# A change to a kernel

A Trainium2 kernel in raw Bass. Each change is traced through the code before it is run; then its result is given, and at the end why.

## The inputs

From the reference program:

~~~python
kernel_name = 'mk_adaln_d2_jaxref_r4_e0c72a'
~~~

The reference program's inputs, by name, type and shape:

~~~text
L0_attn_x: float32 [2, 2048, 256]
L0_attn_W_kv_down: float32 [256, 128]
L0_attn_W_k_up: float32 [128, 256]
L0_attn_W_v_up: float32 [128, 256]
L0_attn_W_q: float32 [256, 256]
L0_attn_W_q_rope: float32 [256, 32]
L0_attn_W_k_rope: float32 [128, 32]
L0_attn_W_o: float32 [256, 256]
L0_ffn_gate_w: float32 [256, 8]
L0_ffn_gate_b: float32 [8]
L0_ffn_w1: float32 [8, 256, 256]
L0_ffn_b1: float32 [8, 256]
L0_ffn_w2: float32 [8, 256, 256]
L0_ffn_b2: float32 [8, 256]
L0_ffn_w3: float32 [8, 256, 256]
L0_ffn_b3: float32 [8, 256]
L0_c: float32 [2, 256]
L0_wmod: float32 [256, 1536]
L1_attn_W_A: float32 [16, 256]
L1_attn_W_V: float32 [256, 256]
L1_attn_W_O: float32 [256, 256]
L1_attn_b_O: float32 [256]
L1_ffn_W_r: float32 [256, 256]
L1_ffn_W_k: float32 [256, 256]
L1_ffn_W_v: float32 [256, 256]
L1_ffn_mu_r: float32 [256]
L1_ffn_mu_k: float32 [256]
L1_c: float32 [2, 256]
L1_wmod: float32 [256, 1536]
~~~

## The kernel

This version passes the check below. Parts that the changes do not touch are left out, as marked.

~~~python
from contextlib import ExitStack
import numpy as np
import concourse.bass as bass
from concourse import mybir
ALU = mybir.AluOpType
ACT = mybir.ActivationFunctionType
AX = mybir.AxisListType
F32 = mybir.dt.float32
F16 = mybir.dt.float16
BF16 = mybir.dt.bfloat16
P = 128
NB = 2
T = 2048
C = 256
KT = C // P
CH = 512
TPC = CH // P
NCH = T // CH
NT = T // P
NH, HD, DR, DC = 16, 16, 32, 128
HG = 4
NG = NH // HG
E = 8
# ... lines 24 to 29 stand in the diff
    def __init__(self, inputs, out):
        self.i, self.out = inputs, out
class Chain:
    def __init__(self, eng, sem):
        self.eng, self.sem, self.base, self.n = eng, sem, 0, 0
    def at(self, base):
        self.base, self.n = base, 0
    def link(self, ins):
        ins.then_inc(self.sem, 1)
        self.n += 1
        self.eng.wait_ge(self.sem, self.base + self.n)
def backwards(ap):
    (pstep, pn), (step, n) = ap.ap
    return bass.AP(ap.tensor, ap.offset + (P - 1) * step, [[pstep, pn], [P * step, n // P], [-step, P]])
def ln_rows(dve, chain, x, tile0, hn, ln, b, it):
    for t in range(TPC):
        ins = dve.bn_stats(ln.st[:, t, :], x[:, tile0 + t, :])
    chain.link(ins)
    dve.memset(ln.gap[:, :], 0.0)
    for t in range(TPC):
        ins = dve.bn_aggr(ln.mv[:, t, :], ln.st[:, t, :])
    ins.then_inc(ln.var_ready[b], 1)
    dve.wait_ge(ln.root_ready[b], it + 1)
    chain.link(dve.reciprocal(ln.rs[:, :], ln.sd[:, :]))
    for t in range(TPC):
        ins = dve.tensor_scalar(hn[:, t, :], x[:, tile0 + t, :], ln.mv[:, t, 0:1], ln.rs[:, t:t + 1],
                                ALU.subtract, ALU.mult)
# ... lines 57 to 60 left out
class LayerNorm:
    def __init__(self, sb, sem):
        self.gap = sb("gap", [1, 1])
        self.st = sb("st", [P, TPC, 6])
        self.mv = sb("mv", [P, TPC, 2])
        self.sd = sb("sd", [P, TPC])
        self.rs = sb("rs", [P, TPC])
# ... lines 68 to 70 left out
def phase_setup(nc, g):
    with ExitStack() as c:
        def sb(n, s, d=F32):
            return c.enter_context(nc.sbuf_tensor("su_" + n, s, d))
        sems = []
        def sem(n):
            sems.append(nc.alloc_semaphore(n))
            return sems[-1]
# ... lines 79 to 85 left out
        wo0 = sb("wo0", [P, NG, C])
# ... lines 87 to 98 left out
        ps = g.ps
# ... lines 100 to 102 left out
        def _(sp):
# ... lines 104 to 111 left out
        def _(act):
# ... lines 113 to 120 left out
        def _(dve):
            ch = Chain(dve, s_chain)
# ... lines 123 to 128 left out
            ch.link(dve.tensor_scalar(ec[:, :, :, :], ec[:, :, :, :], 1.0, None, ALU.add))
            ch.link(dve.reciprocal(sc[:, :, :, :], ec[:, :, :, :]))
            dve.tensor_tensor(sc[:, :, :, :], sc[:, :, :, :], cT[:, :, :, :], ALU.mult).then_inc(s_silu, 1)
            dve.wait_ge(s_mod, 1)
            colp = ps[:, 0, 0:2 * 4 * KT * NB].rearrange("p (l j k b) -> p l j k b", l=2, j=4, k=KT)
            for j in range(4):
                dve.tensor_scalar(g.mod[:, :, j, :, :], colp[:, :, j, :, :], float(j % 2), None, ALU.add)
            for l in range(2):
                for b in range(NB):
                    n = l * NB + b
                    dve.wait_ge(s_gate, n + 1)
                    ch.link(dve.tensor_copy(craw[:, l, b, :, :], ps[:, 1 + n, :].rearrange("p (j c) -> p j c", j=2)))
            ch.link(dve.scalar_tensor_tensor(gabs[:, :, :, :, :], craw[:, :, :, :, :], -1.0, craw[:, :, :, :, :],
                                             ALU.mult, ALU.max))
            ch.link(dve.tensor_scalar(gabs[:, :, :, :, :], gabs[:, :, :, :, :], 0.25, None, ALU.max))
            ch.link(dve.tensor_scalar(gsgn[:, :, :, :, :], craw[:, :, :, :, :], 0.0, 2.0, ALU.is_ge, ALU.mult))
            ch.link(dve.scalar_tensor_tensor(craw[:, :, :, :, :], gsgn[:, :, :, :, :], -1.0, gabs[:, :, :, :, :],
                                             ALU.add, ALU.mult))
            for b in range(NB):
                for k in range(NG):
                    dve.tensor_tensor(g.wog[:, b, k, :], wo0[:, k, :], craw[:, 0, b, 0, :], ALU.mult)
                for k in range(KT):
                    dve.tensor_tensor(g.wo1g[:, b, k, :], wo1[:, k, :], craw[:, 1, b, 0, :], ALU.mult)
                    dve.tensor_tensor(g.wv1g[:, b, k, :], wv1[:, k, :], craw[:, 1, b, 1, :], ALU.mult)
                dve.tensor_tensor(g.bo1g[:, b, :], bo1[:, :], craw[0:1, 1, b, 0, :], ALU.mult)
                dve.tensor_copy(g.gb0[:, b, :], craw[0:E, 0, b, 1, :])
        @block.tensor
        def _(pe):
            pe.wait_ge(s_silu, 1)
            for l in range(2):
                for j, chunk in enumerate((SA, CA, SB, CB)):
# ... lines 160 to 166 left out
            for l in range(2):
                for b in range(NB):
                    for j, chunk in enumerate((GA, GB)):
# ... lines 170 to 177 left out
def phase_project(nc, g):
    with ExitStack() as c:
        def sb(n, s, d=F32):
            return c.enter_context(nc.sbuf_tensor("pj_" + n, s, d))
        sems = []
        def sem(n):
            sems.append(nc.alloc_semaphore("pj_" + n))
            return sems[-1]
        ps = g.ps
# ... lines 187 to 193 left out
        hn = sb("hn", [P, NB, TPC, C])
# ... lines 195 to 202 left out
        va = sb("va", [P, NB, TPC, NH, 32])
        w_ld = sem("w_ld")
        ln = LayerNorm(sb, sem)
        chain_s = sem("chain")
# ... lines 207 to 221 left out
        def slot(b, name):
            n = b * NO + OUTS.index(name)
# ... lines 224 to 228 left out
        def _(pool):
# ... lines 230 to 233 left out
        def _(sp):
# ... lines 235 to 242 left out
            with sp.Fori(0, NCH) as it:
                for b in range(NB):
                    cols = bass.ds(b * T + it * CH, CH)
                    sp.wait_ge(rope_ready[b], 2 * it + 3)
                    sp.dma_start(g.d_qrh[:, cols], roth[0:32, b, 0, :]).then_inc(stored[b], 16)
                    sp.dma_start(g.d_krh[:, cols], roth[0:32, b, 1, :]).then_inc(stored[b], 16)
                    sp.wait_ge(hi_ready[b], 4 * it + 5)
                    sp.wait_ge(lo_ready[b], 4 * it + 5)
                    for n, (dh, dl) in enumerate(((g.d_qh, g.d_ql), (g.d_kh, g.d_kl))):
# ... lines 252 to 255 left out
                    sp.dma_start(g.d_va[:, bass.ds(b * NT + it * TPC, TPC), :],
                                 va[:, b].rearrange("p t h d -> p t (h d)")).then_inc(stored[b], 16)
            for b in range(NB):
                sp.wait_ge(stored[b], 16 * NST * NCH + 1)
        @block.vector
        def _(dve):
            ch = Chain(dve, chain_s)
# ... lines 263 to 265 left out
            with dve.Fori(0, NCH) as it:
                for b in range(NB):
                    ch.at((it * NB + b) * links)
                    dve.wait_ge(tr_done[b], 2 * it + 1)
                    ln_rows(dve, ch, g.x, b * NT + it * TPC, hn[:, b], ln, b, it).then_inc(hn_ready[b], 1)
# ... lines 271 to 276 left out
                    def rope(name, n):
                        bk, _, o = slot(b, name)
                        dve.wait_ge(out_ready, it * NB * NO + o + 1)
                        dve.tensor_tensor(rc[:, :], ps[0:64, 2 + bk, :], cs[0:64, cols], ALU.mult)
                        ins = dve.tensor_tensor(rsn[:, :], ps[64:128, 2 + bk, :], cs[64:128, cols], ALU.mult)
                        ch.link(ins)
                        ch.link(dve.tensor_tensor(rot[:, :], rc[:, :], rsn[:, :], ALU.add))
                        ch.link(dve.tensor_copy(roth[:, b, n, :], rot[:, :]))
                        r0, r1 = (0, 32) if n == 0 else (32, 0)
                        dst = g.bq if n == 0 else g.bk
                        dve.tensor_tensor(dst[r0:r0 + 32, b, cols], rot[r0:r0 + 32, :], roth[r0:r0 + 32, b, n, :],
                                          ALU.subtract)
                        dve.tensor_copy(dst[r1:r1 + 32, b, cols], roth[r1:r1 + 32, b, n, :]).then_inc(rope_ready[b], 1)
                    low("q0", 0, 0, 0)
                    low("q1", 0, 1, 1)
                    rope("qr", 0)
                    rope("kr", 1)
# ... lines 294 to 296 left out
        def _(act):
            act.wait_ge(init_done, 3)
            with act.Fori(0, NCH) as it:
                for b in range(NB):
# ... lines 301 to 305 left out
                    def ready(name):
                        bk, _, o = slot(b, name)
                        act.wait_ge(out_ready, it * NB * NO + o + 1)
                        return ps[:, 2 + bk, :]
                    act.activation(ckv[:, b, :], ready("ckv"), ACT.Copy).then_inc(ckv_ready[b], 1)
                    act.wait_ge(stored[b], 16 * NST * it + 1)
                    act.activation(hi[:, b, 0, 0, :], ready("q0"), ACT.Copy).then_inc(hi_ready[b], 1)
                    act.activation(hi[:, b, 0, 1, :], ready("q1"), ACT.Copy).then_inc(hi_ready[b], 1)
                    act.activation(hi[:, b, 1, 0, :], ready("k0"), ACT.Copy).then_inc(hi_ready[b], 1)
                    act.activation(hi[:, b, 1, 1, :], ready("k1"), ACT.Copy).then_inc(hi_ready[b], 1)
                    for j, name in enumerate(("v0", "v1")):
                        act.activation(va[:, b, 2 * j:2 * j + 2, :, 0:HD].rearrange("p t h d -> p (t h) d"),
                                       ready(name).rearrange("p (n d) -> p n d", d=HD),
                                       ACT.Copy).then_inc(va_ready[b], 1)
        @block.tensor
        def _(pe):
            pe.wait_ge(w_ld, 16 * 7)
            with pe.Fori(0, NCH) as it:
                for b in range(NB):
                    pe.wait_ge(hn_ready[b], it + 1)
                    for k in range(KT):
                        pe.wait_ge(ht_ready[1 - b], 2 * it + 2 * b + 1)
                        for t in range(TPC):
                            ins = pe.transpose(ps[:, k, t * P:(t + 1) * P], hn[:, b, t, k * P:(k + 1) * P], g.ident[:, :])
                        ins.then_inc(tr_done[b], 1)
                    def freed(name):
                        bk, turn, _ = slot(b, name)
                        for s, v in readers(bk, turn):
                            pe.wait_ge(s, v + 1)
                    def readers(bk, turn):
# ... lines 336 to 346 left out
                        if name in ("q0", "q1", "k0", "k1"):
                            k = ("q0", "q1", "k0", "k1").index(name)
# ... lines 349 to 351 left out
                    def product(name, pairs):
                        freed(name)
                        bk, _, _ = slot(b, name)
                        for n, (w, m) in enumerate(pairs):
# ... lines 356 to 364 left out
                    product("k0", [(wku[:, 0:P], ckv[:, b, :])])
                    product("k1", [(wku[:, P:C], ckv[:, b, :])])
                    for j, name in enumerate(("v0", "v1")):
                        freed(name)
                        bk, _, _ = slot(b, name)
                        for t in range(2):
                            tok = (2 * j + t) * P
                            ins = pe.matmul(ps[:, 2 + bk, t * C:(t + 1) * C], ckv[:, b, tok:tok + P], wvu[:, :],
                                            start=True, stop=True)
                        ins.then_inc(out_ready, 1)
    nc.clear_and_free_semaphores(sems)
    nc.all_engine_barrier()
def attn_steps():
    return [(qc, kb) for qc in reversed(range(NCH)) for kb in range(TPC * (qc + 1))]
def max_items():
    return [(h, qb, j) for qb in range(NT) for h in range(HG) for j in range(qb // TPC + 1)]
# ... lines 381 to 387 stand in the diff
        return range(NI * (s - M0) // (M_END - M0), NI * (s + 1 - M0) // (M_END - M0))
    chunk_end = {}
# ... lines 390 to 402 stand in the diff
        def sem(n):
            return c.enter_context(nc.semaphore("at_" + n))
        ps = g.ps
        sq = sb("sq", [P, NB, HG, T], F16)
        sk = sb("sk", [P, NB, HG, T], F16)
        vl = sb("vl", [P, NB, NT, HG * 32])
        pr = sb("pr", [P, 2, 2, 2, CH])
        mx = sb("mx", [P, HG, NT, NCH])
        mm = sb("mm", [P, NB, P])
# ... lines 412 to 422 stand in the diff
        mm_init, mm_ready, mt_ready = sem("mm_init"), sem("mm_ready"), sem("mt_ready")
        small_free = sem("small_free")
        sc_ready = [sem(f"sc_ready{f}") for f in range(2)]
        exp_done = [sem(f"exp_done{f}") for f in range(2)]
        pv_done = [sem(f"pv_done{f}") for f in range(2)]
        on_ready, w_ready = sem("on_ready"), sem("w_ready")
        O, SMALL, MAXB = 4, 5, 6
        NLD = 7
# ... lines 431 to 459 stand in the diff
                def heads(d):
                    return d[rows, cols].rearrange("(h d) n -> d h n", d=HD)
                if not (isinstance(grp, int) and grp == 0):
                    sp.wait_ge(pv_done[(NS - 1) % 2], (index(grp - 1, b) + 1) * (NS // 2) + 1)
                for dst, src in ((sq[0:16, b], g.d_qh), (sk[0:16, b], g.d_kh), (sq[48:64, b], g.d_ql),
                                 (sk[48:64, b], g.d_kh), (sq[64:80, b], g.d_qh), (sk[64:80, b], g.d_kl)):
                    sp.dma_start(dst, heads(src)).then_inc(ld[b], 16)
                sp.dma_start(vl[:, b], g.d_va[:, b * NT:(b + 1) * NT, bass.ds(grp * (HG * 32), HG * 32)])\
                  .then_inc(ld[b], 16)
            def shift(grp, b, use):
# ... lines 470 to 480 stand in the diff
                shift(grp + 1, 0, after(grp, 1))
                load(grp + 1, 1)
            shift(NG - 1, 1, after(NG - 1, 0))
        @block.tensor
        def _(pe):
            def maxima(v, grp, b, i):
                h, qb, j = ITEMS[i]
                lo, hi_ = j * CH, min(j * CH + CH, (qb + 1) * P)
                bank = MAXB + i % 2
                if not (isinstance(v, int) and v * NI + i - 1 <= 0):
                    pe.wait_ge(mx_done, v * NI + i - 1)
                diag = hi_ == (qb + 1) * P
                ins = pe.matmul(ps[:, bank, 0:hi_ - lo], sq[0:127, b, h, qb * P:(qb + 1) * P], sk[0:127, b, h, lo:hi_],
                                start=True, stop=not diag)
                if diag:
                    ins = pe.matmul(ps[:, bank, hi_ - lo - P:hi_ - lo], g.identb[:, :], masks[:, 1, :],
                                    start=False, stop=True)
                ins.then_inc(mx_ready, 1)
            def turn_maxima(v, b, use):
                pe.wait_ge(mm_ready, v + 1)
# ... lines 501 to 514 stand in the diff
                    t = kb - TPC * qc
                    off = max(t, 0) * P
                    q = slice(qc * CH + off, (qc + 1) * CH)
                    k = slice(kb * P, (kb + 1) * P)
                    f = h // 2
                    if h % 2 == 0:
                        pe.wait_ge(exp_done[f], u * NS + n + 1)
                    ins = pe.matmul(ps[:, h, off:CH], sk[:, b, h, k], sq[:, b, h, q], start=True, stop=False)
                    ins = pe.matmul(ps[:, h, off:CH], g.bk[:, b, k], g.bq[:, b, q], start=False, stop=t < 0)
                    if t >= 0:
# ... lines 525 to 544 stand in the diff
                        if items:
                            maxima(u + 1, *nxt, items.pop(0))
                        if s < NS:
# ... lines 548 to 570 stand in the diff
                    off = max(kb - TPC * qc, 0) * P
                    act.wait_ge(pv_done[n % 2], u * (NS // 2) + n // 2 + 1)
                    for f in range(2):
# ... lines 574 to 583 stand in the diff
                h, qb, j = ITEMS[i]
                width = min(CH, (qb + 1) * P - j * CH)
                dve.wait_ge(mx_ready, v * NI + i + 1)
                dve.tensor_reduce(mx[:, h, qb, j:j + 1], ps[:, MAXB + i % 2, 0:width], AX.X, ALU.max)\
                   .then_inc(mx_done, 1)
            def final(v, b):
                dve.wait_ge(mx_done, v * NI + NI)
                dst = mm[:, b, 0:HG * NT].rearrange("p (h t) -> p h t", h=HG)
                for a in range(NCH):
                    tq = slice(a * TPC, (a + 1) * TPC)
                    ins = dve.tensor_reduce(dst[:, :, tq], mx[:, :, tq, 0:a + 1], AX.X, ALU.max)
                ins.then_inc(mm_ready, 1)
            def negate(v, b):
                dve.wait_ge(mt_ready, v + 1)
                dve.tensor_scalar(mr[:, b, :], ps[0:HG * NT, SMALL, 0:P], -1.0 / SHIFT_UNIT, None, ALU.mult)\
                   .then_inc(small_free, 1)
            for i in range(NI):
# ... lines 601 to 632 stand in the diff
    with ExitStack() as c:
        def sb(n, s, d=F32):
            return c.enter_context(nc.sbuf_tensor("ro_" + n, s, d))
        def sem(n):
            return c.enter_context(nc.semaphore("ro_" + n))
        ps = g.ps
        hn = sb("hn", [P, NB, TPC, C])
        gw = sb("gw", [P, KT, E])
        gbias = sb("gbias", [E, 1])
        before = sb("before", [P, E, E])
        lg = sb("lg", [E, NB, T])
        nmax = sb("nmax", [E, NB])
        gsum = sb("gsum", [E, NB])
        grec = sb("grec", [E, NB])
        pn = sb("pn", [P, NB * NT, E])
        wins = sb("wins", [P, NB * NT, E, E])
# ... lines 649 to 651 left out
        w_ld, chain_s = sem("w_ld"), sem("chain")
# ... lines 653 to 663 left out
        def _(sp):
# ... lines 665 to 668 left out
            sp.dma_start(before[:, :, :], g.i["before"]).then_inc(w_ld, 16)
# ... lines 670 to 673 left out
        def _(dve):
            ch = Chain(dve, chain_s)
            with dve.Fori(0, NCH) as it:
                for b in range(NB):
                    ch.at((it * NB + b) * LN_LINKS)
                    dve.wait_ge(tr_done[b], 2 * it + 1)
                    ln_rows(dve, ch, g.x, b * NT + it * TPC, hn[:, b], ln, b, it).then_inc(hn_ready[b], 1)
            ch.at(NCH * NB * LN_LINKS)
            dve.wait_ge(w_ld, 48)
            for b in range(NB):
                dve.wait_ge(lg_ready[b], NCH + 1)
# ... lines 685 to 687 left out
            ch.link(dve.reciprocal(grec[:, :], gsum[:, :]))
            for b in range(NB):
                dve.tensor_scalar(lg[:, b, :], lg[:, b, :], grec[:, b:b + 1], None, ALU.mult).then_inc(pr_ready, 1)
            dve.wait_ge(pt_done, 1)
            ch.link(dve.tensor_copy(pn[:, :, :], ps[:, 0, 0:NB * NT * E].rearrange("p (t e) -> p t e", e=E)))
# ... lines 693 to 696 left out
            ch.link(dve.tensor_tensor(ties[:, :, :, :], other, mine, ALU.is_equal))
            ch.link(dve.tensor_tensor(ties[:, :, :, :], ties[:, :, :, :],
                                      before[:, :, :].unsqueeze(1).to_broadcast(shape), ALU.mult))
            ch.link(dve.tensor_tensor(wins[:, :, :, :], wins[:, :, :, :], ties[:, :, :, :], ALU.add))
            ch.link(dve.tensor_reduce(rank[:, :, :], wins[:, :, :, :], AX.X, ALU.add))
            dve.tensor_scalar(pn[:, :, :], rank[:, :, :], 2.0, None, ALU.is_lt).then_inc(ind_ready, 1)
            dve.wait_ge(it_ready, NB * NCH)
            dve.tensor_tensor(wt[:, :, :], lg[:, :, :], g.chosen[:, :, :], ALU.mult).then_inc(wt_ready, 1)
        @block.scalar
        def _(act):
            act.wait_ge(w_ld, 48)
            with act.Fori(0, NCH) as it:
# ... lines 709 to 722 left out
            for n in range(NB * NCH):
                act.wait_ge(it_done, n + 1)
                act.activation(g.chosen[:, n // NCH, (n % NCH) * CH:(n % NCH + 1) * CH], ps[0:E, 1 + n % 4, :],
                               ACT.Copy).then_inc(it_ready, 1)
        @block.tensor
        def _(pe):
            pe.wait_ge(w_ld, 48)
            with pe.Fori(0, NCH) as it:
                for b in range(NB):
                    pe.wait_ge(hn_ready[b], it + 1)
                    for k in range(KT):
                        pe.wait_ge(ht_ready[1 - b], 2 * it + 2 * b + 1)
                        for t in range(TPC):
# ... lines 736 to 750 left out
            for n in range(NB * NCH):
                if n >= 4:
                    pe.wait_ge(it_ready, n - 3)
                for t in range(TPC):
                    ins = pe.transpose(ps[0:E, 1 + n % 4, t * P:(t + 1) * P], pn[:, n * TPC + t, :], g.ident[:, :])
                ins.then_inc(it_done, 1)
def phase_experts(nc, g):
    with ExitStack() as c:
        def sb(n, s, d=F32):
            return c.enter_context(nc.sbuf_tensor("ex_" + n, s, d))
        def sem(n):
            return c.enter_context(nc.semaphore("ex_" + n))
        ps = g.ps
# ... lines 764 to 769 left out
        vacc = sb("vacc", [P, 2, KT, NB * NCH])
        vt = sb("vt", [P, E, KT])
        vtk = sb("vtk", [P, KT, E])
        vg = sb("vg", [E, NB, C])
        NC_ = NB * NCH
# ... lines 775 to 781 left out
        chain_s, v_tr, v_ready, o_ready, x_done = (sem("chain"), sem("v_tr"), sem("v_ready"), sem("o_ready"),
                                                   sem("x_done"))
        SEQ = [(l, s - l) for s in range(NBODY + 2) for l in range(3) if 0 <= s - l < NBODY]
        PAIR = {key: n % 4 for n, key in enumerate(SEQ)}
# ... lines 786 to 788 left out
        def _(sp):
            for s in (*vt_done, *act_h, *dve_h, dve_y, act_v):
                sp.sem_inc(s, 1)
            with sp.Fori(0, E // 2) as it:
                for p in range(2):
                    e = it * 2 + p
                    sp.wait_ge(vt_done[p], it + 1)
                    for l, src in enumerate((g.i["w1"], g.i["w2"], g.i["w3"])):
# ... lines 797 to 802 left out
        def _(pe):
            with pe.Fori(0, E // 2) as it:
                for n, (l, cc) in enumerate(SEQ):
# ... lines 806 to 813 left out
                    for m in range(3):
                        if left[m] is None:
# ... lines 816 to 831 left out
            for n in range(NB * NT // 2):
# ... lines 833 to 836 left out
                for t in range(2):
                    tt = 2 * n + t - b * NT
                    ins = pe.matmul(ps[:, 1 + n % 4, t * C:(t + 1) * C], g.chosen[:, b, tt * P:(tt + 1) * P], vg[:, b, :],
# ... lines 840 to 842 left out
        def _(act):
# ... lines 844 to 862 left out
        def _(dve):
            ch = Chain(dve, chain_s)
            with dve.Fori(0, E // 2) as it:
                for s in range(NBODY + 4):
                    for l, h in ((0, h1), (1, h2)):
                        cc = s - l
                        if 0 <= cc < NBODY:
                            dve.wait_ge(ready[l], it * NBODY + cc + 1)
                            dve.tensor_scalar(h[:, cc % 2, 1, :], ps[:, 2 * PAIR[l, cc] + 1, :],
                                              bias[:, cc // NC_, l, 1:2], 0.0, ALU.add, ALU.max).then_inc(dve_h[l], 1)
                    cc = s - 2
                    if 0 <= cc < NBODY:
# ... lines 875 to 877 left out
                        for o in range(KT):
                            ins = dve.scalar_tensor_tensor(h3[:, cc % 2, o, :], ps[:, 2 * PAIR[2, cc] + o, :],
                                                           bias[:, p, 2, o:o + 1], wb[:, p, chunk * CH:(chunk + 1) * CH],
                                                           ALU.add, ALU.mult)
                        ins.then_inc(dve_y, 1)
                    cc = s - 4
                    if 0 <= cc < NBODY and cc % NC_ == NC_ - 1:
                        p = cc // NC_
                        dve.wait_ge(act_v, it * NBODY + cc + 2)
                        dve.tensor_reduce(vt[:, bass.ds(it * 2 + p, 1), :].rearrange("p e k -> p (e k)"),
                                          vacc[:, p], AX.X, ALU.add).then_inc(vt_done[p], 1)
# ... lines 889 to 891 left out
            for b in range(NB):
                dve.tensor_tensor(vg[:, b, :], ps[0:E, 0, 0:C], g.gb0[:, b, :], ALU.mult).then_inc(v_ready, 1)
            for n in range(NB * NT // 2):
                dve.wait_ge(o_ready, n + 1)
                xs = g.x[:, 2 * n:2 * n + 2, :]
                dve.tensor_tensor(xs, xs, ps[:, 1 + n % 4, :].rearrange("p (t c) -> p t c", t=2), ALU.add)\
                   .then_inc(x_done, 1)
def phase_mix(nc, g):
    with ExitStack() as c:
        def sb(n, s, d=F32):
            return c.enter_context(nc.sbuf_tensor("mi_" + n, s, d))
        def sem(n):
            return c.enter_context(nc.semaphore("mi_" + n))
        ps = g.ps
        hn = sb("hn", [P, NB, TPC, C])
# ... lines 907 to 915 left out
        w_ld, chain_s = sem("w_ld"), sem("chain")
# ... lines 917 to 931 left out
        def _(pool):
            pool.memset(zero[:, :, :], 0.0).then_inc(zn_ready, 1)
        @block.sync
        def _(sp):
# ... lines 936 to 951 left out
        def _(dve):
            ch = Chain(dve, chain_s)
            with dve.Fori(0, NCH) as it:
                for b in range(NB):
                    ch.at((it * NB + b) * LN_LINKS)
                    dve.wait_ge(tr_done[b], 2 * it + 1)
                    ln_rows(dve, ch, g.x, b * NT + it * TPC, hn[:, b], ln, b, it).then_inc(hn_ready[b], 1)
                    for j in range(2):
                        dve.wait_ge(v_done[b], 2 * it + j + 1)
                        dve.tensor_copy(vn[:, bass.ds(b * NT + it * TPC + 2 * j, 2), :],
                                        ps[:, 4 + 2 * b + j, :].rearrange("p (t c) -> p t c", t=2)).then_inc(v_ready[b], 1)
            ch.at(NCH * NB * LN_LINKS)
            for b in range(NB):
                dve.wait_ge(z_ready[b], NCH + 1)
# ... lines 966 to 968 left out
            ch.link(dve.reciprocal(zrec[:, :], zsum[:, :]))
            for b in range(NB):
                dve.tensor_scalar(z[:, b, :], z[:, b, :], zrec[:, b:b + 1], None, ALU.mult).then_inc(zn_ready, 1)
# ... lines 972 to 979 left out
        def _(act):
            with act.Fori(0, NCH) as it:
                for b in range(NB):
# ... lines 983 to 989 left out
                    act.activation(z[:, b, bass.ds(it * CH, CH)].rearrange("h (t n) -> h t n", n=P),
                                   backwards(ps[0:NH, 2 + b, :]), ACT.Copy,
# ... lines 992 to 997 left out
        def _(pe):
            pe.wait_ge(w_ld, 32)
            with pe.Fori(0, NCH) as it:
                for b in range(NB):
                    pe.wait_ge(hn_ready[b], it + 1)
                    for k in range(KT):
                        pe.wait_ge(ht_ready[1 - b], 2 * it + 2 * b + 1)
                        for t in range(TPC):
# ... lines 1006 to 1012 left out
                    for j in range(2):
                        pe.wait_ge(v_ready[b], 2 * it + j + 1)
                        for t in range(2):
                            tok = (2 * j + t) * P
                            for k in range(KT):
                                ins = pe.matmul(ps[:, 4 + 2 * b + j, t * C:(t + 1) * C], ht[:, b, k, tok:tok + P],
                                                wv[:, k, :], start=(k == 0), stop=(k == KT - 1))
                        ins.then_inc(v_done[b], 1)
            for b in range(NB):
                pe.wait_ge(v_ready[b], 2 * NCH + 1)
# ... lines 1023 to 1032 left out
def phase_mix_out(nc, g):
    with ExitStack() as c:
        def sem(n):
            return c.enter_context(nc.semaphore("mo_" + n))
        ps = g.ps
        at = c.enter_context(nc.sbuf_tensor("mo_at", [P, 2, KT, CH], F32))
# ... lines 1039 to 1042 left out
        N = NB * NCH
        block = c.enter_context(nc.Block())
        @block.tensor
        def _(pe):
            def turn(n):
                for k in range(KT):
                    if n:
                        pe.wait_ge(at_ready, KT * (n - 1) + k + 1)
                    for t in range(TPC):
                        ins = pe.transpose(ps[:, k, t * P:(t + 1) * P], g.mixed[:, n * TPC + t, k * P:(k + 1) * P],
# ... lines 1053 to 1055 left out
            for n in range(N):
                b = n // NCH
# ... lines 1058 to 1060 left out
                for j in range(2):
# ... lines 1062 to 1064 left out
                    for t in range(2):
                        tok = (2 * j + t) * P
                        out = ps[:, 2 + m % 4, t * C:(t + 1) * C]
                        for k in range(KT):
                            pe.matmul(out, at[:, n % 2, k, tok:tok + P], g.wo1g[:, b, k, :], start=(k == 0), stop=False)
# ... lines 1070 to 1072 left out
        def _(act):
            for n in range(N):
                if n >= 2:
                    act.wait_ge(o_ready, 2 * (n - 1))
                for k in range(KT):
                    act.wait_ge(tr_done, KT * n + k + 1)
                    act.activation(at[:, n % 2, k, :], ps[:, k, :], ACT.Copy).then_inc(at_ready, 1)
# ... lines 1080 to 1082 left out
        def _(dve):
            for m in range(2 * N):
                dve.wait_ge(o_ready, m + 1)
                xs = g.x[:, 2 * m:2 * m + 2, :]
                dve.tensor_tensor(xs, xs, ps[:, 2 + m % 4, :].rearrange("p (t c) -> p t c", t=2), ALU.add)\
# ... lines 1088 to 1097 left out
            dve.reciprocal(g.rs[:, :], sd[:, :])
def phase_ffn(nc, g):
    with ExitStack() as c:
        def sb(n, s, d=F32):
            return c.enter_context(nc.sbuf_tensor("ff_" + n, s, d))
        def sem(n):
            return c.enter_context(nc.semaphore("ff_" + n))
        ps = g.ps
        hn = sb("hn", [P, NB, TPC, C])
# ... lines 1107 to 1113 left out
        r = sb("r", [P, NB, TPC, C])
        kr = sb("kr", [P, NB, KT, CH])
        ka = sb("ka", [P, NB, KT, CH])
        y = sb("y", [P, NB, TPC, C])
        w_ld, chain_s, zero_done = sem("w_ld"), sem("chain"), sem("zero_done")
# ... lines 1119 to 1132 left out
        def _(pool):
            pool.memset(ht[:, :, :, CH:CH + 1], 0.0).then_inc(zero_done, 1)
            with pool.Fori(0, NCH) as it:
                for b in range(NB):
                    pool.wait_ge(v_done[b], 2 * it + 1)
                    for k in range(KT):
                        pool.wait_ge(kr_ready[b], 2 * it + k + 2)
                        pool.tensor_tensor(ka[:, b, k, :], kr[:, b, k, :], kr[:, b, k, :], ALU.mult)\
                            .then_inc(ka_ready[b], 1)
        @block.sync
        def _(sp):
# ... lines 1144 to 1148 left out
            with sp.Fori(0, NCH) as it:
# ... lines 1150 to 1153 left out
            for b in range(NB):
                sp.wait_ge(stored[b], 16 * NCH + 1)
        @block.vector
        def _(dve):
            ch = Chain(dve, chain_s)
            dve.wait_ge(w_ld, 48)
            ch.at(0)
            ch.link(dve.tensor_scalar(omu[:, :, :], mu[:, :, :], -1.0, 1.0, ALU.mult, ALU.add))
            links = 1 + 2
            with dve.Fori(0, NCH) as it:
                for b in range(NB):
                    ch.at((it * NB + b) * links + 1)
                    dve.wait_ge(tr_done[b], 2 * it + 1)
                    for t in range(TPC):
                        tile = b * NT + it * TPC + t
                        ins = dve.tensor_scalar(hn[:, b, t, :], g.x[:, tile, :], g.mv[:, tile, 0:1], g.rs[:, bass.ds(tile, 1)],
                                                ALU.subtract, ALU.mult)
                    ins.then_inc(hn_ready[b], 1)
                    dve.wait_ge(ht_ready[b], 3 * it + 4)
                    for q in range(2):
                        for k in range(KT):
                            ins = dve.tensor_scalar(xp[:, q, k, :], ht[:, b, k, 0:CH], omu[:, q, k:k + 1], None, ALU.mult)
                    ch.link(ins)
                    for q in range(2):
                        for k in range(KT):
                            ins = dve.scalar_tensor_tensor(xm[:, b, q, k, :], ht[:, b, k, 1:CH + 1], mu[:, q, k:k + 1],
                                                           xp[:, q, k, :], ALU.mult, ALU.add)
                    ins.then_inc(xm_ready[b], 1)
                    dve.wait_ge(stored[b], 16 * it + 1)
                    for j in range(2):
# ... lines 1184 to 1186 left out
                        ch.link(dve.tensor_tensor(ys, r[:, b, 2 * j:2 * j + 2, :],
                                                  ps[:, 4 + j, :].rearrange("p (t c) -> p t c", t=2), ALU.mult))
                        dve.tensor_tensor(ys, ys, g.x[:, bass.ds(b * NT + it * TPC + 2 * j, 2), :], ALU.add)\
                           .then_inc(y_ready[b], 1)
        @block.scalar
        def _(act):
            act.wait_ge(zero_done, 1)
            with act.Fori(0, NCH) as it:
                for b in range(NB):
                    act.wait_ge(xm_ready[b], it + 1)
                    act.activation(ht[:, b, :, 0:1], ht[:, b, :, CH:CH + 1], ACT.Copy).then_inc(ht_ready[b], 1)
# ... lines 1198 to 1210 left out
        def _(pe):
            pe.wait_ge(w_ld, 48)
            with pe.Fori(0, NCH) as it:
                for b in range(NB):
                    o = 1 - b
                    pe.wait_ge(hn_ready[b], it + 1)
                    for k in range(KT):
                        pe.wait_ge(ht_ready[o], 3 * it + 3 * b + 1)
                        for t in range(TPC):
# ... lines 1220 to 1229 left out
                    for j in range(2):
                        for t in range(2):
                            tok = (2 * j + t) * P
                            for k in range(KT):
                                ins = pe.matmul(ps[:, 6 + j, t * C:(t + 1) * C], xm[:, b, 0, k, tok:tok + P],
# ... lines 1235 to 1238 left out
                    for j in range(2):
                        for t in range(2):
                            tok = (2 * j + t) * P
                            for k in range(KT):
                                ins = pe.matmul(ps[:, 4 + j, t * C:(t + 1) * C], ka[:, b, k, tok:tok + P],
# ... lines 1244 to 1246 left out
def adaln_two_layers(nc, args, out):
    g = Shared(args, out)
    with ExitStack() as c:
        def sb(n, s, d=F32):
            return c.enter_context(nc.sbuf_tensor(n, s, d))
        def dram(n, s, d):
            return nc.dram_tensor(n, s, d).ap()
        g.ps = c.enter_context(nc.psum_tensor("ps", [P, 8, 512], F32))
# ... lines 1255 to 1263 left out
        g.wog = sb("wog", [P, NB, NG, C])
# ... lines 1265 to 1270 left out
        g.d_qrh = dram("d_qrh", [DR, NB * T], F16)
        g.d_krh = dram("d_krh", [DR, NB * T], F16)
# ... lines 1273 to 1276 left out
        with ExitStack() as a:
            g.bq = a.enter_context(nc.sbuf_tensor("bq", [P, NB, T], F16))
            g.bk = a.enter_context(nc.sbuf_tensor("bk", [P, NB, T], F16))
# ... lines 1280 to 1291 left out
def constants():
    i = np.arange(P)
    mask = np.stack([np.where(i[:, None] > i[None, :], NEG, 0.0), np.where(i[None, :] > i[:, None], NEG, 0.0)], 1)
# ... lines 1295 to 1298 left out
    before = np.broadcast_to(np.arange(E)[None, :] < np.arange(E)[:, None], (P, E, E))
    return {"ident": np.eye(P), "mask": mask, "cs": cs, "before": before}
def layout(w):
# ... lines 1302 to 1305 left out
    wo = np.zeros((NG, HG, 32, C), np.float32)
# ... lines 1307 to 1334 left out
~~~

## The check

Each version is built for the chip and then run in the instruction-level simulator with its race detector on. The run must end, and the outputs must be finite and agree with the reference within bounds. A version can fail by a data race, a semaphore race, a deadlock, NaN or inf, wrong values, a read of memory that it has not written, or a refusal by the build. The simulator fills memory that was never written with NaN and refuses most reads of bytes that still belong to an earlier tile.

## Change 1, to the kernel above

~~~diff
--- before.py
+++ after.py
@@ -24,6 +24,7 @@
 EPS = 1e-5
 INV_SCALE = 1.0 / float(np.sqrt(HD + DR))
 NEG = -1.0e30
+W_LAG = 5
 SHIFT_UNIT = 64.0
 SA, CA, GA, SB, CB, GB = range(6)
 class Shared:
@@ -381,7 +382,7 @@
 def phase_attention(nc, g):
     STEPS, ITEMS = attn_steps(), max_items()
     NS, NI = len(STEPS), len(ITEMS)
-    M0, M_END = 4, 37
+    M0, M_END = 4, 36
     def items_of(s):
         if not M0 <= s < M_END:
             return range(0)
@@ -390,13 +391,26 @@
     for n, (qc, kb) in enumerate(STEPS):
         chunk_end[qc] = n
     qcs = list(reversed(range(NCH)))
-    o_slot = {chunk_end[qc] + 2: i for i, qc in enumerate(qcs)}
-    w_slot = {chunk_end[qc] + 4 + p: (i, p) for i, qc in enumerate(qcs) for p in range(2)}
-    SLOTS = max(w_slot) + 1
+    o_at = {chunk_end[qc] + 2: i for i, qc in enumerate(qcs)}
+    w_at = {chunk_end[qc] + W_LAG + p: (i, p) for i, qc in enumerate(qcs) for p in range(2)}
+    PARTS = 4
+    r_at = {chunk_end[qc] + 3: i for i, qc in enumerate(qcs)}
+    TAIL = max(w_at) + 1 - NS
+    LATE = sum(1 for r in w_at if r >= NS)
+    TURN = M_END + 1
     W_USES = 2 * NCH
     USES = W_USES + 1
-    w_use = {s: sum(1 for r in w_slot if r < s) + (1 if M_END + 1 < s else 0) for s in w_slot}
-    m_use = sum(1 for r in w_slot if r <= M_END + 1)
+    w_slots = sorted(r % NS for r in w_at)
+    m_use = sum(1 for r in w_slots if r <= TURN)
+    def uses_before(u, s, late):
+        return u * USES + (1 - LATE - late + sum(1 for r in w_slots if r < s) + (1 if s > TURN else 0))
+    def events(u, b, s, grp, table):
+        found = []
+        if s in table:
+            found.append((table[s], u, b, grp))
+        if NS + s in table and not (isinstance(u, int) and u == 0):
+            found.append((table[NS + s], u - 1, 1 - b, grp - (1 - b)))
+        return found
     with ExitStack() as c:
         def sb(n, s, d=F32):
             return c.enter_context(nc.sbuf_tensor("at_" + n, s, d))
@@ -412,11 +426,13 @@
         mr = sb("mr", [HG * NT, NB, P], F16)
         gap = sb("gap", [1, 1])
         ol = sb("ol", [P, CH])
+        oc = sb("oc", [P, CH])
         orc = sb("orc", [P, CH])
         on = sb("on", [P, 2, CH])
-        chain_s = sem("chain")
-        init_q, init_k = sem("init_q"), sem("init_k")
-        once = sem("once")
+        inverted = sem("inverted")
+        sums_moved, out_moved = sem("sums_moved"), sem("out_moved")
+        init = [sem(f"init{b}") for b in range(NB)]
+        once = [sem(f"once{b}") for b in range(NB)]
         ld = [sem(f"ld{b}") for b in range(NB)]
         shift_ld = [sem(f"shift_ld{b}") for b in range(NB)]
         mx_ready, mx_done = sem("mx_ready"), sem("mx_done")
@@ -431,29 +447,35 @@
         masks = g.maskb
         block = c.enter_context(nc.Block())
         def units(eng, body):
+            body(0, 0, False)
             with eng.Fori(0, NG - 1) as grp:
-                body(grp, 0, False)
                 body(grp, 1, False)
-            body(NG - 1, 0, False)
+                body(grp + 1, 0, False)
             body(NG - 1, 1, True)
         def index(grp, b):
             return grp * NB + b
         @block.gpsimd
         def _(pool):
-            pool.memset(sq[:, :, :, :], 0.0).then_inc(init_q, 1)
-            pool.memset(sk[0:96, :, :, :], 0.0).then_inc(init_k, 1)
-            pool.wait_ge(init_k, 1)
-            pool.memset(sk[96:P, :, :, :], SHIFT_UNIT).then_inc(init_k, 1)
+            for b in range(NB):
+                pool.memset(sk[64:P, b, :, :], SHIFT_UNIT).then_inc(init[b], 1)
+            def body(grp, b, last):
+                u = index(grp, b)
+                for i in range(NCH):
+                    pool.wait_ge(inverted, (u * NCH + i + 1) * PARTS)
+                    if not (isinstance(u, int) and u * NCH + i < 2):
+                        pool.wait_ge(w_ready, u * W_USES + 2 * i - 1)
+                    pool.wait_ge(out_moved, u * NCH + i + 2)
+                    pool.tensor_tensor(on[:, i % 2, :], oc[:, :], orc[:, :], ALU.mult).then_inc(on_ready, 1)
+            units(pool, body)
         @block.sync
         def _(sp):
-            for s in (*exp_done, on_ready, w_ready, *pv_done):
+            for s in (*exp_done, on_ready, w_ready, *pv_done, sums_moved, out_moved):
                 sp.sem_inc(s, 1)
-            sp.wait_ge(init_q, 1)
-            sp.wait_ge(init_k, 2)
-            for b in range(NB):
+            def rope(b):
+                sp.wait_ge(init[b], 2)
                 for h in range(HG):
-                    sp.dma_start(sq[16:48, b, h, :], g.d_qrh[:, b * T:(b + 1) * T]).then_inc(once, 16)
-                    sp.dma_start(sk[16:48, b, h, :], g.d_krh[:, b * T:(b + 1) * T]).then_inc(once, 16)
+                    sp.dma_start(sq[16:48, b, h, :], g.d_qrh[:, b * T:(b + 1) * T]).then_inc(once[b], 16)
+                    sp.dma_start(sk[16:48, b, h, :], g.d_krh[:, b * T:(b + 1) * T]).then_inc(once[b], 16)
             def load(grp, b):
                 rows = bass.ds(grp * (HG * HD), HG * HD)
                 cols = slice(b * T, (b + 1) * T)
@@ -470,11 +492,13 @@
                 sp.wait_ge(small_free, use)
                 sp.dma_start(sq[P - 1:P, b].rearrange("p h (t q) -> p (h t) q", q=P), mr[:, b, :])\
                   .then_inc(shift_ld[b], 16)
+            rope(0)
             load(0, 0)
+            rope(1)
             load(0, 1)
             shift(0, 0, 1)
             def after(grp, b):
-                return index(grp, b) * USES + 1 + m_use + 1
+                return uses_before(index(grp, b), TURN, 0) + w_slots.count(TURN) + 1
             with sp.Fori(0, NG - 1) as grp:
                 shift(grp, 1, after(grp, 0))
                 load(grp + 1, 0)
@@ -501,14 +525,38 @@
                 if not (isinstance(use, int) and use == 0):
                     pe.wait_ge(small_free, use)
                 pe.transpose(ps[:, SMALL, 0:P], mm[:, b, :], g.ident[:, :]).then_inc(mt_ready, 1)
-            pe.wait_ge(once, 16 * 4 * HG)
+            pe.wait_ge(once[0], 16 * 2 * HG)
             pe.wait_ge(ld[0], 16 * NLD)
             for i in range(NI):
                 maxima(0, 0, 0, i)
             turn_maxima(0, 0, 0)
+            def weighted(grp, b, n):
+                u = index(grp, b)
+                qc, kb = STEPS[n]
+                off = max(kb - TPC * qc, 0) * P
+                if kb == 0:
+                    pe.wait_ge(sums_moved, u * NCH + qcs.index(qc) + 1)
+                    pe.wait_ge(out_moved, u * NCH + qcs.index(qc) + 1)
+                for f in range(2):
+                    pe.wait_ge(exp_done[f], u * NS + n + 2)
+                for h in range(HG):
+                    ins = pe.matmul(ps[32 * h:32 * h + 32, O, off:CH], vl[:, b, kb, 32 * h:32 * h + 32],
+                                    pr[:, n % 2, h // 2, h % 2, off:CH], start=(kb == 0),
+                                    stop=(kb == TPC * (qc + 1) - 1))
+                ins.then_inc(pv_done[n % 2], 1)
+            def output(u, b, grp, i, p, use):
+                pe.wait_ge(on_ready, u * NCH + i + 2)
+                pe.wait_ge(small_free, use)
+                for t in range(2):
+                    tok = (2 * p + t) * P
+                    ins = pe.matmul(ps[:, SMALL, t * C:(t + 1) * C], on[:, i % 2, tok:tok + P],
+                                    g.wog[:, b, grp, :], start=True, stop=True)
+                ins.then_inc(w_ready, 1)
             def body(grp, b, last):
                 u = index(grp, b)
                 nxt = (grp, 1) if b == 0 else (grp + 1, 0)
+                before = (grp, 0) if b == 1 else (grp - 1, 1)
+                first = isinstance(u, int) and u == 0
                 pe.wait_ge(shift_ld[b], (grp + 1) * 16)
                 def scores(n, h):
                     qc, kb = STEPS[n]
@@ -525,20 +573,10 @@
                         ins = pe.matmul(ps[:, h, off:off + P], g.identb[:, :], masks[:, 0, :], start=False, stop=True)
                     if h % 2 == 1:
                         ins.then_inc(sc_ready[f], 1)
-                def weighted(n):
-                    qc, kb = STEPS[n]
-                    off = max(kb - TPC * qc, 0) * P
-                    if kb == 0:
-                        pe.wait_ge(on_ready, u * NCH + qcs.index(qc) + 1)
-                    for f in range(2):
-                        pe.wait_ge(exp_done[f], u * NS + n + 2)
-                    for h in range(HG):
-                        ins = pe.matmul(ps[32 * h:32 * h + 32, O, off:CH], vl[:, b, kb, 32 * h:32 * h + 32],
-                                        pr[:, n % 2, h // 2, h % 2, off:CH], start=(kb == 0),
-                                        stop=(kb == TPC * (qc + 1) - 1))
-                    ins.then_inc(pv_done[n % 2], 1)
-                for s in range(SLOTS):
+                for s in range(NS + (TAIL if last else 0)):
                     if s == M0 and not last:
+                        if first:
+                            pe.wait_ge(once[1], 16 * 2 * HG)
                         pe.wait_ge(ld[nxt[1]], (nxt[0] + 1) * (16 * NLD))
                     items = [] if last else list(items_of(s))
                     for h in range(HG):
@@ -548,23 +586,26 @@
                             scores(s, h)
                     for i in items:
                         maxima(u + 1, *nxt, i)
+                    if s == 0 and not first:
+                        weighted(*before, NS - 1)
                     if 1 <= s <= NS:
-                        weighted(s - 1)
-                    if s in w_slot:
-                        i, p = w_slot[s]
-                        pe.wait_ge(on_ready, u * NCH + i + 2)
-                        late = 1 if last and M_END + 1 < s else 0
-                        pe.wait_ge(small_free, u * USES + 1 + w_use[s] - late)
-                        for t in range(2):
-                            tok = (2 * p + t) * P
-                            ins = pe.matmul(ps[:, SMALL, t * C:(t + 1) * C], on[:, i % 2, tok:tok + P],
-                                            g.wog[:, b, grp, :], start=True, stop=True)
-                        ins.then_inc(w_ready, 1)
-                    if s == M_END + 1 and not last:
-                        turn_maxima(u + 1, nxt[1], u * USES + 1 + m_use)
+                        weighted(grp, b, s - 1)
+                    if s < NS:
+                        for (i, p), v, vb, vg in events(u, b, s, grp, w_at):
+                            output(v, vb, vg, i, p, uses_before(u, s, 1 if last and s > TURN else 0))
+                    else:
+                        for (i, p), v, vb, vg in events(u + 1, 1 - b, s - NS, grp + b, w_at):
+                            output(v, vb, vg, i, p, uses_before(u + 1, s - NS, 1))
+                    if s == TURN and not last:
+                        turn_maxima(u + 1, nxt[1], uses_before(u, s, 0) + w_slots.count(TURN))
             units(pe, body)
         @block.scalar
         def _(act):
+            def move(u, i):
+                n_end = chunk_end[qcs[i]]
+                act.wait_ge(pv_done[n_end % 2], u * (NS // 2) + n_end // 2 + 2)
+                act.wait_ge(on_ready, u * NCH + i + 1)
+                act.activation(oc[:, :], ps[:, O, :], ACT.Copy).then_inc(out_moved, 1)
             def body(grp, b, last):
                 u = index(grp, b)
                 for n, (qc, kb) in enumerate(STEPS):
@@ -574,10 +615,15 @@
                         act.wait_ge(sc_ready[f], u * NS + n + 1)
                         act.activation(pr[:, n % 2, f, :, off:CH], ps[:, 2 * f:2 * f + 2, off:CH], ACT.Exp,
                                        scale=INV_SCALE).then_inc(exp_done[f], 1)
+                    for (i, v) in [(i, v) for i, v, _, _ in events(u, b, n + 1, grp, o_at)]:
+                        move(v, i)
+                if last:
+                    move(u, NCH - 1)
             units(act, body)
         @block.vector
         def _(dve):
-            ch = Chain(dve, chain_s)
+            for b in range(NB):
+                dve.memset(sq[64:P, b, :, :], 0.0).then_inc(init[b], 1)
             dve.memset(mm[:, :, :], 0.0).then_inc(mm_init, 1)
             dve.wait_ge(mm_init, 1)
             def maxima(v, i):
@@ -601,32 +647,43 @@
                 maxima(0, i)
             final(0, 0)
             negate(0, 0)
+            def move(u, i):
+                n_end = chunk_end[qcs[i]]
+                dve.wait_ge(pv_done[n_end % 2], u * (NS // 2) + n_end // 2 + 2)
+                dve.wait_ge(on_ready, u * NCH + i + 1)
+                dve.memset(gap[:, :], 0.0)
+                dve.stream_shuffle(ol[:, :], ps[:, O, :], [16 + r % 16 for r in range(32)]).then_inc(sums_moved, 1)
+            def invert(part, first_after):
+                q = slice(part * (CH // PARTS), (part + 1) * (CH // PARTS))
+                if first_after is not None:
+                    dve.wait_ge(sums_moved, first_after)
+                dve.reciprocal(orc[:, q], ol[:, q]).then_inc(inverted, 1)
+            def add(u, b, i, p):
+                dve.wait_ge(w_ready, u * W_USES + 2 * i + p + 2)
+                xs = g.x[:, b * NT + qcs[i] * TPC + 2 * p:b * NT + qcs[i] * TPC + 2 * p + 2, :]
+                dve.tensor_tensor(xs, xs, ps[:, SMALL, :].rearrange("p (t c) -> p t c", t=2), ALU.add)\
+                   .then_inc(small_free, 1)
             def body(grp, b, last):
                 u = index(grp, b)
                 nb = 1 - b
-                ch.at(u * (2 * NCH))
-                for s in range(SLOTS):
+                for s in range(NS + (TAIL if last else 0)):
+                    here = (u, b, s, grp) if s < NS else (u + 1, 1 - b, s - NS, grp + b)
+                    parts = list(range(1, PARTS)) if events(*here, r_at) else []
                     if not last:
-                        for i in items_of(s):
+                        for n, i in enumerate(items_of(s)):
+                            if n and parts:
+                                invert(parts.pop(0), None)
                             maxima(u + 1, i)
-                    if s in o_slot:
-                        i = o_slot[s]
-                        n_end = chunk_end[qcs[i]]
-                        dve.wait_ge(pv_done[n_end % 2], u * (NS // 2) + n_end // 2 + 2)
-                        dve.memset(gap[:, :], 0.0)
-                        ch.link(dve.stream_shuffle(ol[:, :], ps[:, O, :], [16 + r % 16 for r in range(32)]))
-                        ch.link(dve.reciprocal(orc[:, :], ol[:, :]))
-                        dve.wait_ge(w_ready, u * W_USES + 2 * max(i - 1, 0) + 1)
-                        dve.tensor_tensor(on[:, i % 2, :], ps[:, O, :], orc[:, :], ALU.mult).then_inc(on_ready, 1)
-                    if s in w_slot:
-                        i, p = w_slot[s]
-                        dve.wait_ge(w_ready, u * W_USES + 2 * i + p + 2)
-                        xs = g.x[:, b * NT + qcs[i] * TPC + 2 * p:b * NT + qcs[i] * TPC + 2 * p + 2, :]
-                        dve.tensor_tensor(xs, xs, ps[:, SMALL, :].rearrange("p (t c) -> p t c", t=2), ALU.add)\
-                           .then_inc(small_free, 1)
+                    for part in parts:
+                        invert(part, None)
+                    for i, v, _, _ in events(*here, o_at):
+                        move(v, i)
+                        invert(0, v * NCH + i + 2)
+                    for (i, p), v, vb, _ in events(*here, w_at):
+                        add(v, vb, i, p)
                     if s == M_END and not last:
                         final(u + 1, nb)
-                    if s == M_END + 1 and not last:
+                    if s == TURN and not last:
                         negate(u + 1, nb)
             units(dve, body)
 def phase_route(nc, g):
~~~

### Trace

1. The hunks in order:
   - `W_LAG = 5` is new, and `M_END` goes from 37 to 36.
   - The tables `o_at`, `w_at`, `r_at`, and `uses_before`, `events` replace the slot tables.
   - Buffer `oc` is new. Semaphores `inverted`, `sums_moved`, `out_moved`, `init[b]`, `once[b]` replace `chain_s`, `init_q`, `init_k`, `once`.
   - The unit order is regrouped. The Pool gets a body writing `on`, and the memsets of `sq`/`sk` shrink to partitions 64 to 127.
   - Sync splits its rope loads per `b`.
   - PE delays the last `weighted` and the late outputs into the next unit.
   - ACT gets `move`, reading bank `O` (4) into `oc`.
   - DVE gets `move`, which shuffles bank `O` into `ol`, plus a quartered `invert` and `add`.

2. Tables. `NS` = 16+12+8+4 = 40, and chunk ends are 15, 27, 35, 39. So `o_at` = {17:0, 29:1, 37:2, 41:3}, `r_at` is one later, and `w_at` has keys 20, 21, 32, 33, 40, 41, 44, 45. `TAIL` = 6, `LATE` = 4, `TURN` = 37, `w_slots` = [0,1,4,5,20,21,32,33]. `NI` = 4·(4+8+12+16) = 160 over 32 steps is 5 items a step, and step 35 ends at 160. `final` at step 36 therefore follows the last item.

3. Does `small_free` still count correctly? The opening `negate` gives 1. In unit 0 the outputs at 20, 21, 32, 33 wait for 1, 2, 3, 4. The turn waits for 0−3+8 = 5, and `negate` then makes 6. Unit 1 at s=0 waits 9−3 = 6, then 7, 8, 9, then 10 at s=20. In the last unit (u=7) s=33 waits 63−3+7 = 67, leaving 68. The tail at s=40 waits 72−3−1 = 68, with no turn in between. `after` gives 9u+6, which is 6 for unit 0. All agree.

4. Do `units` and `events` name the right predecessor? The order is (0,0), then (grp,1),(grp+1,0) three times, then (3,1). For b=1 a late event returns (u−1, 0, grp); for b=0 it returns (u−1, 1, grp−1). The tail passes (8, 0, s−40, 4) and gets back (7, 1, 3). Correct.

5. Are the shortened memsets enough? Rows 0:16, 48:64 and 64:80 come from `load`, and 16:48 from `rope`. Rows 80:127 are 0 in `sq` and 64 in `sk`, product 0. Row 127 carries the shift times `SHIFT_UNIT`, and `maxima` stops at 127. `sp.wait_ge(init[b], 2)` needs both the Pool and the DVE increment, and comes before that `b`'s loads. `once[b]` receives 8 DMAs × 16 = 128, exactly `16 * 2 * HG`. PE waits on `once[1]` at `M0` of unit 0, before it first touches b=1. No unwritten read here.

6. Can `load` overwrite operands of the delayed `weighted`? It waits for `pv_done[1]` at (index+1)·20+1, which only step 39 supplies. PE issues that at s=0 of the next unit, while it needs the loaded data at s=4. Neither overwrite nor cycle.

7. Does the Pool chain close?
   - `on` slot reuse: `w_ready` ≥ 8u+2i−1 equals initial 1 plus both outputs of item i−2, across units too (u=1, i=0: 7 = 1+6).
   - `oc`: ACT waits `on_ready` ≥ 4u+i+1, so the preceding multiply is finished. The Pool waits `out_moved` ≥ 4u+i+2, the fresh copy.
   - `orc`: the multiply waits four `inverted` increments per item, and the next DVE `move` waits for the preceding multiply.
   - `ol`: `invert(0, v*NCH+i+2)` waits for the shuffle before reading, and parts 1 to 3 follow on DVE.

   The Pool's operands `on`, `oc`, `orc` are all SBUF, so the bar on GpSimd touching PSUM is respected.

8. Is there a deadlock at a chunk change? At s=17 PE issues scores(17) and the step's maxima, then `weighted(16)` waits for both move counts ≥ 2. ACT moves after exp 16, waiting `pv_done[1]` ≥ 9 = 1+8, supplied by `weighted(15)` at s=16. DVE drains the s=17 items and moves. Across units, PE at s=0 runs step 39 and then output (2,0), whose `on_ready` depends on DVE parts at s=38. DVE adds at s=0 and moves at s=1, in time for `weighted(0)`. ACT moves after exp 0. In the tail, step 39 comes at s=40, the moves follow, the inversions come at 41 and 42, and the outputs at 44 and 45. No cycle.

9. Is bank `O` protected against PE? `weighted` at kb=0 waits both `sums_moved` and `out_moved` ≥ 4u+idx+1, so PE cannot restart the bank before either reader finishes.

10. Are the two readers ordered against each other? ACT runs:
   `act.wait_ge(pv_done[n_end % 2], ...)`, `act.wait_ge(on_ready, u * NCH + i + 1)`, `act.activation(oc[:, :], ps[:, O, :], ACT.Copy)`.
   DVE runs the same two waits with the same values, then `dve.stream_shuffle(ol[:, :], ps[:, O, :], ...)`. For u=0, i=0 both wait for `pv_done[1]` ≥ 9 and `on_ready` ≥ 1. Neither waits for the other's `sums_moved` or `out_moved`; only PE and Pool wait on `out_moved`, and DVE's wait on `sums_moved` is for its own shuffle. Both read 128 partitions × 512 fp32 words of bank 4, so all four quadrants coincide.

11. Does some earlier dependency separate them indirectly? ACT may be delayed by exp 16 and DVE by maxima of s=17, but no edge runs from one's read to the other's start. At i=1 (s=29) and i=3 (s=1 of the next unit) the shape repeats. The tiny `gap` memset delays DVE without ordering anything. The removed code had DVE alone read bank `O`, for both shuffle and multiply; moving the copy to ACT created the pair.

12. Is read against read harmless? The Trainium skill's "PSUM — Partial Sum Buffer" page says otherwise: two engines on one bank and quadrant at once raise `PSUM_COLLISION`, ScalarE-read with VectorE-read included, and the colliding readers mostly get wrong data. It asks for semaphore guards by bank × quadrant. No printed semaphore supplies one here.

13. Weighing. Counts, initial contents, slot reuse and progress all close. The SBUF total cannot be formed from the printed lines; `oc` adds 2 KiB per partition. What stays open is the unordered ACT/DVE access to bank 4, released by the same `pv_done` event at each chunk end, so overlap is likely on the first one. The forecast is a PSUM bank conflict. The remaining doubt is whether the checker flags two reads; if it does not, the version should pass.

Verdict before the run: it fails with a data race (chance of passing: 42 in 100).

### Result

The version failed with a data race.

~~~text
PsumBankConflict: PSUM bank conflict (core 0): DVE READ(ps) and the earlier Activation READ(ps) both use PSUM bank 4, partitions 0-31, and nothing orders them: the earlier instruction is Activation instruction #121 and engine DVE is only synchronized with Activation instructions through #120.
Prior Instruction I-6619 : ACT Activation wait:S[at_on_ready]>=1 out=[dt.float32@at_oc_set:[[512, 128], [1, 512]]] in=[dt.float32@ps_set+2048:[[4096, 128], [1, 512]], 0, 1, 0] func=ActivationFunctionType.Copy  update:S[at_out_moved]++1
Current Instruction I-8153 : DVE StreamShuffle out=[dt.float32@at_ol_set:[[512, 128], [1, 512]]] in=[dt.float32@ps_set+2048:[[4096, 128], [1, 512]]] mask=(16, 17, 18, 19, 20, 21, 22, 23, 24, 25, 26, 27, 28, 29, 30, 31, 16, 17, 18, 19, 20, 21, 22, 23, 24, 25, 26, 27, 28, 29, 30, 31)  update:S[at_sums_moved]++1
~~~

## Trying a fix

Step 10 found it: Activation #121 is the ACT copy into `oc`, the DVE StreamShuffle fills `ol`, both read bank 4, and DVE is synchronized only through #120. The shuffle must wait for that item's `out_moved`; ACT then keeps no wait on DVE's maxima.

~~~diff
--- before.py
+++ after.py
@@ -652,4 +652,5 @@
                 dve.wait_ge(pv_done[n_end % 2], u * (NS // 2) + n_end // 2 + 2)
                 dve.wait_ge(on_ready, u * NCH + i + 1)
+                dve.wait_ge(out_moved, u * NCH + i + 2)
                 dve.memset(gap[:, :], 0.0)
                 dve.stream_shuffle(ol[:, :], ps[:, O, :], [16 + r % 16 for r in range(32)]).then_inc(sums_moved, 1)
~~~

`out_moved` starts at 1, so `u * NCH + i + 2` is reached by exactly this item's ACT copy. The next copy needs a later chunk's `weighted`, which waits for this shuffle's `sums_moved`, so every pair is ordered. ACT's move needs only earlier inversions and PE's `weighted(n_end)`, also across units and in the tail, so no cycle appears. The remaining risk is a second fault behind this early stop, in left-out lines or the new Pool handoff. Chance of passing: 80 in 100.

The patched version passed the check.

The simulator's pass confirms the order on bank 4; the patched version was not run on a chip. The patch cures the fault: `move` serves every item, so one wait covers all, and it gives up the overlap of copy and shuffle. Two remarks go too far. "ACT then keeps no wait on DVE's maxima" holds only directly, since scores sit behind maxima that wait for `mx_done`. "Needs only earlier inversions" omits the preceding Pool multiply, which `on_ready` counts, and its `w_ready` wait; PE issues the outputs counted there before `weighted(n_end)`, so they close no cycle.

## Why change 1 failed

The deciding rule, stated by the message and by the Trainium skill's "PSUM — Partial Sum Buffer" page, is that two engines on one bank and quadrant need an order, reads against reads included. Before the change DVE alone did both reads of bank `O`, the shuffle and the multiply.

A chip would be harmed when the reads overlap: the skill page measured ScalarE-read with VectorE-read raising `PSUM_COLLISION` with mostly wrong reads. This kernel on a chip: not run.

The trace in hindsight. Steps 10 to 12 decided it, and they hold. The first run settles step 13's open doubt, since the checker does flag two reads. The patched version keeps the tables, the Pool chain, the shortened memsets and both waits of `weighted` from steps 2 to 9, so its pass supports those closures on the simulator. It also fits the SBUF total that step 13 could not form.

To carry over. When a change leaves two engines accessing one PSUM bank and quadrant, check that semaphore waits, directly or through a chain, order the two accesses, even when both are reads, and not only each against the matmuls.
